# Graph layer: gated edge messages summed per destination node, then normalized

A Trainium2 kernel in raw Bass, and a series of changes to it. Each change is traced through the code, then its result is given.

Edges are handled in steps of four columns of 128: 33 list groups, whose running sums go along each partition, and 16 near groups, whose sums are made by matmuls with 0/1 matrices. In each step gpsimd gathers source rows (and, for list groups, destination rows) by indirect DMA into rings of four slots, sync loads the edge attributes, and the tensor engine transposes them and runs the two layers. The vector engine adds biases and forms the sums, while the scalar engine applies ReLU, the sigmoid gate and part of the normalization. Finished list rows lie in `stash`, 14 groups deep, until gpsimd scatters them to `out`; near blocks and plain node chunks are stored by sync. Semaphores order everything, with transfers awaited at their full counts, and a slower `general` path runs when the flag `unsorted` is set.

## The inputs

The reference program's inputs, by name, type and shape:

~~~text
x: float32 [100000, 128]
src: int32 [25000]
dst: int32 [25000]
edge_attr_128: float32 [25000, 128]
edge_weight1: float32 [25000, 1]
L0_gnn_W1: float32 [384, 128]
L0_gnn_b1: float32 [128]
L0_gnn_W2: float32 [128, 128]
L0_gnn_b2: float32 [128]
L0_gnn_Wa: float32 [129, 1]
L0_gnn_ba: float32 [1]
~~~

## The kernel

This version passes the check below. Parts that the changes do not touch are left out, as marked.

~~~python
from contextlib import ExitStack
import concourse.bass as bass
from concourse import mybir
from concourse.alu_op_type import AluOpType as ALU
ACT = mybir.ActivationFunctionType
F32 = mybir.dt.float32
I32 = mybir.dt.int32
AX_X = mybir.AxisListType.X
P = 128
EPS = 1e-5
FAR = 1 << 20
G = 4
RING = 4
SLOTS = 6
TRIO = 3
ROWS = 11
STATS = 6
DT = 64
DG = DT // G
LISTS = 3
LT = 44
LG = LT // G
E0 = DT * P
LIST_E = LT * P
HEAD_T = 8
NB = 91
ND = NB * P
CHUNK = ROWS * P
KG = (1, 1, 1, 1, 2, 2, 2, 2, 2, 2, 3, 3, 3, 3, 3, 4)
KA = (1, 2, 2, 2, 2, 3, 3, 3, 3, 3, 4, 4, 4, 4, 4, 4)
LOW = 48
FINAL = {15: 91, 14: 91, 13: 70, 12: 70, 11: 70, 10: 70, 9: 37, 8: 37, 7: 37, 6: 37,
         5: 14, 4: 14, 3: 14, 2: 4, 1: 4, 0: 4}
V_LOW = 77
LIST_CHUNKS = (15, 39, 63)
S_, D_ = "list", "near"
STEPS = (
# ... lines 38 to 43 left out
K = len(STEPS)
STEP_OF = {at: k for k, at in enumerate(STEPS)}
SCATTERS = {15: (0, 1), 18: (2, 3), 21: (4, 5), 24: (6, 7), 27: (8, 9), 29: (10,),
            32: (11, 12), 35: (13, 14), 38: (15, 16), 41: (17, 18), 44: (19, 20), 46: (21,),
            48: tuple(range(22, 33))}
STASH_G = 14
NEAR_OUT = {4: (77, 91), 5: (70, 77), 13: (59, 70), 14: (48, 59), 15: (37, 48), 19: (26, 37),
            20: (14, 26), 23: (4, 14), 25: (0, 4)}
NEAR_BATCHES = tuple(sorted(NEAR_OUT))
BATCHES = 26
HEAD_STEP = {l: STEP_OF[(S_, LG * (l + 1) - 1)] + 1 for l in range(LISTS)}
TAIL_STEP = {l: STEP_OF[(S_, LG * l)] + 1 for l in range(1, LISTS)}
V_STEP = 7
ACT_ROWS = (7, 7, 8)
NEAR_ACT = 6
BESIDE = 8
SSTEPS = 13
RSQRT_BITS = 0x5F3759DF
def near_number(g):
    return DG - 1 - g
def step_near(n):
    return STEP_OF[(D_, DG - 1 - n)]
def is_list(k):
    return 0 <= k < K and STEPS[k][0] == S_
def is_near(k):
    return 0 <= k < K and STEPS[k][0] == D_
def half_of(n, widths):
    return 8 * (n % 2) if widths[DG - 1 - n] <= 2 else 0
def before_in_buffer(n, widths):
    alone = n == 0 or widths[DG - 1 - n] > 2 or widths[DG - n] > 2
    return n if alone else n - 1
def sum_uses():
    uses = []
    for k in range(K + 1):
        if is_near(k - 1):
            uses += [(D_, near_number(STEPS[k - 1][1]), j) for j in range(G)]
        if k == V_STEP:
            uses.append(("v",))
        for l in range(LISTS):
            if k == TAIL_STEP.get(l):
                uses.append(("tail", l))
            if k == HEAD_STEP[l]:
                uses.append(("head", l))
    return {u: i for i, u in enumerate(uses)}
USE = sum_uses()
USES = list(USE)
EXTRAS = [u for u in USES if u[0] != D_]
def list_groups_of(b):
    return [STEPS[k - 1][1] for k in (2 * b - 1, 2 * b) if is_list(k - 1)]
# ... lines 93 to 104 left out
COLS = [columns(b)[0] for b in range(BATCHES)]
WIDTH = [columns(b)[1] for b in range(BATCHES)]
WIDEST = max(WIDTH)
NEAR_IN = {0: (76, 91), 1: (62, 76), 2: (48, 62), 6: (32, 48), 8: (16, 32), 10: (0, 16)}
NEAR_PIECES = 3
ADDED_BEFORE = {4: 2, 5: 2, 13: 6, 14: 6, 15: 6, 19: 10, 20: 10, 23: 13, 25: 16}
def stats_of(b):
    return (TRIO if "nodes" in COLS[b] else 0) + len(list_groups_of(b)) + (b in NEAR_OUT)
STATS_BEFORE = [sum(stats_of(b) for b in range(n)) for n in range(BATCHES + 1)]
def build(nc, x, src, dstw, attr, conf, W1, b1, W2, b2, Wa, ba, out):
    N, F = x.shape
    T = src.shape[1]
    assert src.shape[0] == P and F == P and T == DT + LISTS * LT
    CHUNKS = -(-(N - ND) // CHUNK)
    assert CHUNKS == 63
    REST_P = (N - ND - (CHUNKS - 1) * CHUNK) // ROWS
    assert (CHUNKS - 1) * CHUNK + REST_P * ROWS == N - ND
    ROOT = float(F) ** 0.5
    with ExitStack() as ctx:
        def sb(name, shape, dt=F32):
            return ctx.enter_context(nc.sbuf_tensor(name, shape, dt))
        def psum(name, shape):
            return ctx.enter_context(nc.psum_tensor(name, shape, F32))
        def sem(name):
            return ctx.enter_context(nc.semaphore(name))
        def sems(name, n):
            return [sem(f"{name}{i}") for i in range(n)]
# ... lines 132 to 144 left out
        lin_const = sb("lin_const", [P, 1])
        src_list = sb("src_list", [P, LISTS, LT], I32)
        dst_list = sb("dst_list", [P, LISTS, LT], I32)
        src_near = sb("src_near", [P, DT], I32)
        row_idx = sb("row_idx", [P, LISTS, LT], I32)
        keep = sb("keep", [P, LISTS, LT])
        is_head = sb("is_head", [P, LISTS, LT])
        lin = sb("lin", [P, T])
        node_of = sb("node_of", [P, DT, 4])
# ... lines 154 to 158 left out
        iota = sb("iota", [P, 4 * P])
        rows_src = sb("rows_src", [P, RING, G, F])
        rows_dst = sb("rows_dst", [P, RING, G, F])
        attr_in = sb("attr_in", [P, RING, G, F])
        near_dst = sb("near_dst", [P, 2, G * P], I32)
        near_x = sb("near_x", [P, 16, F])
# ... lines 165 to 168 left out
        weight = sb("weight", [P, 2, G])
        raw = sb("raw", [P, 2, G, F])
        logit = sb("logit", [P, 2, G])
        gated = sb("gated", [P, 2, G, F])
        acc = sb("acc", [P, 2, G, F])
        head = sb("head", [P, 2, F])
        tail = sb("tail", [P, 2, F])
        stash = sb("stash", [P, STASH_G * G, F])
        near = sb("near", [P, NB, F])
        nodes = sb("nodes", [P, SLOTS, ROWS, F])
        stats = sb("stats", [P, 2, WIDEST, STATS])
        sc_calc = sb("sc_calc", [P, 5, WIDEST])
        sc = sb("sc", [P, 2, 2, WIDEST])
        early = stash[:].rearrange("p t f -> p (t f)")
        def at(offset, n, dt=F32):
            t = early[:, offset:offset + n]
            return t if dt is F32 else t.bitcast(dt)
        LW = LISTS * (LT + 2)
        dst_win = at(0, LW, I32).rearrange("p (l w) -> p l w", l=LISTS)
        dst_f = at(256, LW).rearrange("p (l w) -> p l w", l=LISTS)
        skip = at(512, LISTS * LT).rearrange("p (l t) -> p l t", l=LISTS)
        long_head = at(768, LISTS * (LT - HEAD_T))
        long_sum = at(900, 4)
        dst_all = at(1024, T + 2, I32)
# ... lines 193 to 195 left out
        near_rows_f = at(2304, 2 * P)
        conf_list = at(2816, LISTS * LT).rearrange("p (l t) -> p l t", l=LISTS)
        w2_turned = at(3072, P)
        firsts = at(3328, DT + 1, I32)
# ... lines 200 to 237 left out
        line = nc.dram_tensor("line", (P * T + 2,), I32, kind="Internal").ap()
        sums_by_node = nc.dram_tensor("sums_by_node", (N, F), F32, kind="Internal").ap()
# ... lines 240 to 243 left out
        def msg(j):
            return msg_ps[:, j // 2, (j % 2) * 256:(j % 2) * 256 + F + 1]
# ... lines 246 to 318 left out
        any_idx_ready = sem("any_idx_ready")
        any_got = sem("any_got")
        any_turn_ps = sem("any_turn_ps")
        any_turned = sem("any_turned")
# ... lines 323 to 337 left out
        block = ctx.enter_context(nc.Block())
        def wait(eng, semaphore, value):
            if value > 0:
                eng.wait_ge(semaphore, value)
        def chunk_parts(c):
            return REST_P if c == CHUNKS - 1 else P
        def chunk_of(view, c):
            n = chunk_parts(c)
            return view[ND + c * CHUNK:ND + c * CHUNK + n * ROWS].rearrange("(p r) f -> p r f", p=n)
        def chunk_of_batch(b, i):
            c = TRIO * b + i
            return c if 0 <= b and c < CHUNKS else None
        def blocks_of(view, low, high):
            return view[low * P:high * P].rearrange("(b p) f -> p b f", p=P)
        def runs(flat, first, width):
            return bass.AP(flat.tensor, first, [[LT, P], [LIST_E, LISTS], [1, width]])
        def list_slot(i):
            return (i % STASH_G) * G
        def table(t, i):
            return t[:, i // LG, (i % LG) * G:(i % LG) * G + G]
        def column(t, i, j):
            return t[:, i // LG, (i % LG) * G + j:(i % LG) * G + j + 1]
        def attr_of(k):
            kind, i = STEPS[k]
            if kind == D_:
                return attr[i * G * P:(i + 1) * G * P].rearrange("(j p) f -> p j f", p=P)
            first = E0 + (i // LG) * LIST_E
            runs_of = attr[first:first + LIST_E].rearrange("(p t) f -> p t f", p=P)
            return runs_of[:, (i % LG) * G:(i % LG) * G + G]
        @block.sync
        def _(sp):
# ... lines 369 to 374 left out
            def load_nodes(c):
                n = chunk_parts(c)
                sp.dma_start(nodes[0:n, c % SLOTS], chunk_of(x, c)).then_inc(x_landed[c % SLOTS], 16)
            def load_attr(k):
                sp.dma_start(attr_in[:, k % RING], attr_of(k)).then_inc(attr_landed[k % RING], 16)
            sp.dma_start(near_rows[0:DT, P:2 * P].bitcast(I32), src_flat[0:E0].rearrange("(t e) -> t e", e=P)
                         ).then_inc(near_in, 16)
# ... lines 382 to 407 left out
            def load_near_dst(n):
                g = DG - 1 - n
                wait(sp, pick_ready, n - 1)
                sp.dma_start(near_dst[:, n % 2, :], bass.AP(line.tensor, 1 + g * G * P, [[0, P], [1, G * P]])
                             ).then_inc(near_dst_landed[n % 2], 16)
# ... lines 413 to 424 left out
            def store_nodes(c):
                u, nth = c % SLOTS, c // SLOTS + 1
                n = chunk_parts(c)
                sp.wait_ge(act_normed[u], nth)
                sp.wait_ge(dve_normed[u], nth)
                sp.dma_start(chunk_of(out, c), nodes[0:n, u]).then_inc(stored[u], 16)
            def reload_nodes(c):
                wait(sp, stored[c % SLOTS], 16 * (c // SLOTS))
                load_nodes(c)
            def store_near(b):
                q = NEAR_BATCHES.index(b)
                low, high = NEAR_OUT[b]
                sp.wait_ge(near_act_normed, q + 1)
                sp.wait_ge(near_dve_normed, q + 1)
                sp.dma_start(blocks_of(out, low, high), near[:, low:high, :]).then_inc(near_stored[q], 16)
            load_near_dst(0)
            load_near_dst(1)
            for c in (1, 2):
                load_nodes(c)
            for k in range(1, RING):
                load_attr(k)
            load_near_x(0)
            def load_near(k):
                if k not in NEAR_IN:
                    return
                low, high = NEAR_IN[k]
                sp.dma_start(near[:, low:high, :], blocks_of(x, low, high)).then_inc(near_landed[low < LOW], 16)
            for k in range(K + 2):
                if k + RING < K:
                    sp.wait_ge(turned_ps_ready, 3 * (k + 1))
                    load_attr(k + RING)
                if is_near(k + 3) and near_number(STEPS[k + 3][1]) > 1:
                    load_near_dst(near_number(STEPS[k + 3][1]))
                if is_near(k + 2) and k > 0:
                    load_near_x(near_number(STEPS[k + 2][1]))
                if k % 2 == 0:
# ... lines 461 to 493 left out
                general(sp)
            sp.nop()
        @block.gpsimd
        def _(pool):
            pool.memset(ident[:], 0.0).then_inc(pool_const, 1)
            pool.memset(shift[:], 0.0).then_inc(pool_const, 1)
            pool.memset(corner[:], 0.0).then_inc(pool_const, 1)
            pool.memset(upper[:], 1.0).then_inc(pool_const, 1)
            pool.memset(ones_all[:], 1.0).then_inc(pool_const, 1)
            pool.wait_ge(pool_const, 5)
            pool.affine_select(out=ident[:], in_=ident[:], compare_op=ALU.not_equal, fill=1.0, base=0,
                               pattern=[[-1, P]], channel_multiplier=1).then_inc(pool_const, 1)
            pool.affine_select(out=upper[:], in_=upper[:], compare_op=ALU.is_gt, fill=0.0, base=0,
                               pattern=[[1, P]], channel_multiplier=-1).then_inc(pool_const, 1)
            pool.affine_select(out=shift[:], in_=shift[:], compare_op=ALU.not_equal, fill=1.0, base=-1,
                               pattern=[[-1, P]], channel_multiplier=1).then_inc(pool_const, 1)
            pool.affine_select(out=corner[:], in_=corner[:], compare_op=ALU.not_equal, fill=1.0, base=1 - P,
                               pattern=[[-1, P]], channel_multiplier=1).then_inc(pool_const, 1)
            def gather_src(k):
                kind, i = STEPS[k]
                if k >= RING:
                    pool.wait_ge(turned_ps_ready, 3 * (k - RING) + 1)
                idx = table(src_list, i) if kind == S_ else src_near[:, i * G:(i + 1) * G]
                for j in range(G):
                    pool.indirect_dma_start(
                        out=rows_src[:, k % RING, j, :], out_offset=None, in_=x[:, :],
                        in_offset=bass.IndirectOffsetOnAxis(ap=idx[:, j:j + 1], axis=0),
                    ).then_inc(src_got[k % RING], 16)
            def gather_dst(i):
                if i >= RING:
                    pool.wait_ge(stashed, i - RING + 1)
                for j in range(G):
                    pool.indirect_dma_start(
                        out=rows_dst[:, i % RING, j, :], out_offset=None, in_=x[:, :],
                        in_offset=bass.IndirectOffsetOnAxis(ap=column(dst_list, i, j), axis=0),
                    ).then_inc(dst_got[i % RING], 16)
            def scatter(i):
                pool.wait_ge(out_ready, i + 1)
                for j in range(G):
                    pool.indirect_dma_start(
                        out=out[:, :], out_offset=bass.IndirectOffsetOnAxis(ap=column(row_idx, i, j), axis=0),
                        in_=stash[:, list_slot(i) + j, :], in_offset=None, bounds_check=last_node, oob_is_err=False,
                    ).then_inc(scattered[i % STASH_G], 16)
            last_node = pool.to_reg(N - 1)
            pool.wait_ge(src_in, 16)
            gather_src(0)
            gather_src(1)
            pool.wait_ge(dst_idx_ready, 1)
            gather_dst(0)
            gather_dst(1)
            for k in range(2, K):
                if k == 2:
                    pool.wait_ge(near_idx_ready, 1)
                gather_src(k)
                if is_list(k):
                    gather_dst(STEPS[k][1])
                for i in SCATTERS.get(k, ()):
                    if i in (0, 11, 22):
                        for u in range(SLOTS):
                            pool.wait_ge(stored[u], 16 * len(range(u, LIST_CHUNKS[i // LG], SLOTS)))
                    if i == 0:
                        pool.wait_ge(list_ready, 2)
                        pool.wait_ge(near_stored[0], 16)
                    scatter(i)
            for g in range(STASH_G):
                pool.wait_ge(scattered[g], 16 * G * len(range(g, LISTS * LG, STASH_G)))
            for q in range(len(NEAR_BATCHES)):
                pool.wait_ge(near_stored[q], 16)
            def get(to, source, idx, semaphore):
                pool.indirect_dma_start(
                    out=to, out_offset=None, in_=source[:, :],
                    in_offset=bass.IndirectOffsetOnAxis(ap=idx, axis=0)).then_inc(semaphore, 16)
            def put(to, idx, rows_, semaphore):
                pool.indirect_dma_start(
                    out=to[:, :], out_offset=bass.IndirectOffsetOnAxis(ap=idx, axis=0),
                    in_=rows_, in_offset=None, bounds_check=N - 1, oob_is_err=False).then_inc(semaphore, 16)
            def general():
                pool.sem_inc(any_start, 1)
                pool.wait_ge(any_cleared, 16 * (CHUNKS + 1))
                with pool.Fori(1, T + 1) as nth:
                    pool.wait_ge(pool_const, 9)
                    pool.wait_ge(any_idx_ready, nth)
                    get(rows_src[:, 0, 0, :], x, any_src[:, 0:1], any_got)
                    get(rows_dst[:, 0, 0, :], x, any_get[:, 0:1], any_got)
                    get(g_sum, sums_by_node, any_get[:, 0:1], any_got)
                    pool.wait_ge(pool_const, 9)
                    pool.wait_ge(any_new, nth)
                    put(sums_by_node, any_put[:, 0:1], g_new, any_put_done)
                    pool.wait_ge(any_put_done, nth * 16)
                    pool.sem_inc(any_start, 1)
                with pool.Fori(1, T + 1) as nth:
                    pool.wait_ge(pool_const, 9)
                    pool.wait_ge(all_idx_ready, nth)
                    get(g_sum, sums_by_node, any_get[:, 0:1], all_got)
                    get(g_x, x, any_get[:, 0:1], all_got)
                    pool.wait_ge(pool_const, 9)
                    pool.wait_ge(all_ready, nth)
                    put(out, any_put[:, 0:1], g_out, all_written)
                pool.wait_ge(all_written, 16 * T)
            pool.wait_ge(flag_ready, 1)
            with pool.If(pool.value_load(unsorted[0:1, 0:1], min_val=0, max_val=1) > 0):
                general()
            pool.nop()
        @block.scalar
        def _(act):
            def turn(k):
                for c in range(3):
                    act.wait_ge(turned_ps_ready, 3 * k + c + 1)
                    act.activation(turned[:, k % 2, c], turn_ps[:, c], ACT.Copy).then_inc(turned_ready, 1)
            def relu(k):
                act.wait_ge(hid_ps_ready, k + 1)
                act.activation(hid[:, k % 2], hid_ps[:], ACT.Relu, bias=b1_col[:, 0:1]).then_inc(hid_ready, 1)
            def gates(k):
                act.wait_ge(logit_ready, k + 1)
                act.activation(weight[:, k % 2], logit[:, k % 2], ACT.Sigmoid).then_inc(weight_ready, 1)
                act.wait_ge(raw_ready, k + 1)
                act.wait_ge(weight_ready, k + 1)
                for j in range(G):
                    act.activation(gated[:, k % 2, j, :], raw[:, k % 2, j, :], ACT.Copy,
                                   scale=weight[:, k % 2, j:j + 1]).then_inc(gated_ready, 1)
            def norm(row, b, col, parts=P):
                return act.activation(row, row, ACT.Identity, scale=sc[0:parts, b % 2, 0, col:col + 1],
                                      bias=sc[0:parts, b % 2, 1, col:col + 1])
            def norm_chunk(b, i):
                c = chunk_of_batch(b, i)
                if c is None:
                    return
                act.wait_ge(scale_ready, 2 * (b + 1))
                n = chunk_parts(c)
                for r in range(ACT_ROWS[i]):
                    last = norm(nodes[0:n, c % SLOTS, r, :], b, COLS[b]["nodes"] + i * ROWS + r, n)
                last.then_inc(act_normed[c % SLOTS], 1)
            def norm_list(b, i):
                act.wait_ge(scale_ready, 2 * (b + 1))
                for j in range(G):
                    row = stash[:, list_slot(i) + j, :]
                    last = norm(row, b, COLS[b][i] + j)
                last.then_inc(out_ready, 1)
            def norm_near(b):
                act.wait_ge(scale_ready, 2 * (b + 1))
                low, high = NEAR_OUT[b]
                for r in range(min(NEAR_ACT, high - low)):
                    last = norm(near[:, low + r, :], b, COLS[b]["near"] + r)
                last.then_inc(near_act_normed, 1)
            act.wait_ge(consts_in, 16 * 8)
            turn(0)
            for k in range(K + 3):
# ... lines 641 to 659 left out
                else:
                    for i in list_groups_of(b)[1:]:
                        norm_list(b, i)
                    act.sem_inc(scale_free, 1)
            def general():
                with act.Fori(1, T + 1) as nth:
                    act.wait_ge(any_turn_ps, nth)
                    for c in range(3):
                        last = act.activation(turned[:, 0, c, 0:P], turn_ps[:, c, 0:P], ACT.Copy)
                    last.then_inc(any_turned, 1)
                    act.wait_ge(any_hid_ps, nth)
                    act.activation(hid[:, 0, 0:P], hid_ps[:, 0:P], ACT.Relu, bias=b1_col[:, 0:1]).then_inc(any_hid, 1)
                    act.wait_ge(any_raw, nth)
                    act.activation(any_weight[:], g_raw[:, F:F + 1], ACT.Sigmoid, bias=any_lin[:, 0:1]
                                   ).then_inc(any_weighed, 1)
                    act.wait_ge(any_weighed, nth)
                    act.activation(g_gated, g_raw[:, 0:F], ACT.Copy, scale=any_weight[:, 0:1]).then_inc(any_gated, 1)
            act.wait_ge(flag_ready, 1)
            with act.If(act.value_load(unsorted[0:1, 0:1], min_val=0, max_val=1) > 0):
                general()
            act.nop()
        @block.tensor
        def _(pe):
# ... lines 683 to 700 left out
            def turn(k):
                kind, i = STEPS[k]
                s = k % RING
                pe.wait_ge(src_got[s], 16 * G * (k // RING + 1))
                for j in range(G):
                    last = pe.transpose(turn_ps[:, 0, j * P:(j + 1) * P], rows_src[:, s, j, :], ident[:])
                last.then_inc(turned_ps_ready, 1)
                if kind == S_:
                    pe.wait_ge(dst_got[i % RING], 16 * G * (i // RING + 1))
                    for j in range(G):
                        last = pe.transpose(turn_ps[:, 1, j * P:(j + 1) * P], rows_dst[:, i % RING, j, :], ident[:])
                else:
                    n = near_number(i)
# ... lines 714 to 721 left out
                last.then_inc(turned_ps_ready, 1)
                pe.wait_ge(attr_landed[s], 16 * (k // RING + 1))
                for j in range(G):
                    last = pe.transpose(turn_ps[:, 2, j * P:(j + 1) * P], attr_in[:, s, j, :], ident[:])
                last.then_inc(turned_ps_ready, 1)
            def hidden(k):
                pe.wait_ge(turned_ready, 3 * k + 3)
                for c in range(3):
                    last = pe.matmul(hid_ps[:], w1[:, c, :], turned[:, k % 2, c, :], start=(c == 0), stop=(c == 2))
                last.then_inc(hid_ps_ready, 1)
            def messages(k):
                pe.wait_ge(hid_ready, k + 1)
                if k == 0:
                    pe.wait_ge(lin_ready, 2)
                for j in range(G):
                    last = pe.matmul(msg(j), hid[:, k % 2, j * P:(j + 1) * P], w2x[:], start=True, stop=True)
                last.then_inc(msg_ready, 1)
            def bank_free(use):
                if use < 2:
                    return
                kind, *which = USES[use - 2]
                if kind == D_:
                    pe.wait_ge(near_added, G * which[0] + which[1] + 1)
                else:
                    pe.wait_ge(extra_taken, EXTRAS.index(USES[use - 2]) + 1)
            def sum_near(k):
# ... lines 748 to 751 left out
                for j in range(G):
# ... lines 753 to 755 left out
                    for w in range(width):
                        b = first + j * width + w
                        last = pe.matmul(sum_ps[:, use % 2, w * P:(w + 1) * P], place[:, b * P:(b + 1) * P],
                                         gated[:, k % 2, j, :], start=True, stop=True)
                    last.then_inc(sum_ready, 1)
            def sum_v():
                use = USE[("v",)]
                bank_free(use)
                pe.wait_ge(head_ready, HEAD_T)
                pe.matmul(sum_ps[:, use % 2, 0:F], v_match[:], head[0:1, 0, :], start=True, stop=True
                          ).then_inc(sum_ready, 1)
            def sum_tail(l):
                use = USE[("tail", l)]
                bank_free(use)
                pe.wait_ge(tail_saved, l)
                pe.matmul(sum_ps[:, use % 2, 0:F], corner[:], tail[:, l - 1, :], start=True, stop=True
                          ).then_inc(sum_ready, 1)
            def sum_head(l):
                use = USE[("head", l)]
                bank_free(use)
                pe.wait_ge(head_ready, HEAD_T * (l + 1))
                pe.matmul(sum_ps[:, use % 2, 0:F], shift[:], head[:, l % 2, :], start=True, stop=True
                          ).then_inc(sum_ready, 1)
            turn(0)
            for k in range(K + 1):
# ... lines 781 to 787 left out
                if k == V_STEP:
                    sum_v()
                for l in range(LISTS):
                    if k == TAIL_STEP.get(l):
                        sum_tail(l)
                    if k == HEAD_STEP[l]:
# ... lines 794 to 798 left out
            def general():
                with pe.Fori(1, T + 1) as nth:
                    pe.wait_ge(any_got, nth * 48)
                    pe.wait_ge(any_attr, nth * 16)
                    pe.transpose(turn_ps[:, 0, 0:P], rows_src[:, 0, 0, :], ident[:])
                    pe.transpose(turn_ps[:, 1, 0:P], rows_dst[:, 0, 0, :], ident[:])
                    pe.transpose(turn_ps[:, 2, 0:P], attr_in[:, 0, 0, :], ident[:]).then_inc(any_turn_ps, 1)
                    pe.wait_ge(any_turned, nth)
# ... lines 807 to 819 left out
        def _(dve):
            done = [0]
            def step(ins):
                done[0] += 1
                ins.then_inc(prep, 1)
            def settle():
                dve.wait_ge(prep, done[0])
# ... lines 827 to 923 left out
            dve.wait_ge(conf_in, 16)
            dve.tensor_scalar(lin[:, 0:LISTS * LT], conf_list.rearrange("p l t -> p (l t)"), wa_conf[:, 0:1],
                              lin_const[:, 0:1], ALU.mult, ALU.add).then_inc(lin_ready, 1)
            dve.tensor_scalar(lin[:, LISTS * LT:T], msg_ps[:, 1, 2 * DT:3 * DT], wa_conf[:, 0:1],
                              lin_const[:, 0:1], ALU.mult, ALU.add).then_inc(lin_ready, 1)
            dve.wait_ge(spread_ps, 1)
# ... lines 930 to 954 left out
                def then(ins, wait_=True):
                    n[0] += 1
                    ins.then_inc(sem_, 1)
                    if wait_:
                        do([row for row in [next(others, None)] if row])
                        dve.wait_ge(sem_, base + n[0])
# ... lines 961 to 978 left out
            def stat_rows(b, some):
                return [(stat_row, b, i, r) for i in some if chunk_of_batch(b, i) is not None for r in range(ROWS)]
            def norm_rows(b, some):
                return [(norm_row, b, i, r) for i in some if chunk_of_batch(b, i) is not None
                        for r in range(ACT_ROWS[i], ROWS)]
            def do(some):
                for row, b, i, r in some:
                    row(b, i, r)
            def stat_row(b, i, r):
                c = chunk_of_batch(b, i)
                u, n = c % SLOTS, chunk_parts(c)
                if r == 0:
                    dve.wait_ge(x_landed[u], 16 * (c // SLOTS + 1))
                ins = dve.bn_stats(stats[0:n, b % 2, COLS[b]["nodes"] + i * ROWS + r, :], nodes[0:n, u, r, :])
                if r == ROWS - 1:
                    ins.then_inc(stat_ready, 1)
            def norm_row(b, i, r):
                c = chunk_of_batch(b, i)
                u, n = c % SLOTS, chunk_parts(c)
                if r == ACT_ROWS[i]:
                    dve.wait_ge(scale_ready, 2 * (b + 1))
                col = COLS[b]["nodes"] + i * ROWS + r
                ins = dve.tensor_scalar(nodes[0:n, u, r, :], nodes[0:n, u, r, :], sc[0:n, b % 2, 0, col:col + 1],
                                        sc[0:n, b % 2, 1, col:col + 1], ALU.mult, ALU.add)
                if r == ROWS - 1:
                    ins.then_inc(dve_normed[u], 1)
            def list_stats(i, b):
                dve.wait_ge(stashed, i + 1)
                for j in range(G):
                    last = dve.bn_stats(stats[:, b % 2, COLS[b][i] + j, :], stash[:, list_slot(i) + j, :])
                last.then_inc(stat_ready, 1)
            def near_stats(b):
                low_, high_ = NEAR_OUT[b]
                dve.wait_ge(near_added, G * ADDED_BEFORE[b])
                dve.wait_ge(v_added, 1)
                for r in range(high_ - low_):
                    last = dve.bn_stats(stats[:, b % 2, COLS[b]["near"] + r, :], near[:, low_ + r, :])
                last.then_inc(stat_ready, 1)
            def near_norm_rows(b):
                if b not in NEAR_OUT:
                    return []
                low_, high_ = NEAR_OUT[b]
                return [(near_norm_row, b, high_, r) for r in range(low_ + NEAR_ACT, high_)]
            def near_norm_row(b, high_, r):
                low_ = NEAR_OUT[b][0]
                if r == low_ + NEAR_ACT:
                    dve.wait_ge(scale_ready, 2 * (b + 1))
                col = COLS[b]["near"] + r - low_
                ins = dve.tensor_scalar(near[:, r, :], near[:, r, :], sc[:, b % 2, 0, col:col + 1],
                                        sc[:, b % 2, 1, col:col + 1], ALU.mult, ALU.add)
                if r == high_ - 1:
                    ins.then_inc(near_dve_normed, 1)
            def near_norms(b):
                assert not near_norm_rows(b)
                dve.wait_ge(scale_ready, 2 * (b + 1))
                dve.sem_inc(near_dve_normed, 1)
            def batch_scales(b, beside):
                n = STATS_BEFORE[b + 1]
                dve.wait_ge(stat_ready, n)
                wait(dve, scale_free, b - 1)
                if not WIDTH[b]:
                    do(beside)
                    dve.sem_inc(scale_step, SSTEPS)
                    dve.sem_inc(scale_ready, 2)
                    return
                scales(stats[:, b % 2, 0:WIDTH[b], :], sc_calc[:, :, 0:WIDTH[b]], sc[:, b % 2, :, 0:WIDTH[b]], scale_step, SSTEPS * b,
                       scale_ready, beside)
            def sum_list(k, beside):
                i = STEPS[k][1]
                l, a = i // LG, i % 2
                base = G * i
                dve.wait_ge(gated_ready, G * k + 1)
                for j in range(G):
                    t = (i % LG) * G + j
                    dve.wait_ge(gated_ready, G * k + j + 1)
                    wait(dve, acc_ready, base + j)
                    if i == 0 and t == 0:
                        dve.tensor_copy(acc[:, a, j, :], gated[:, k % 2, j, :]).then_inc(acc_ready, 1)
                    elif t == 0:
                        use = USE[("tail", l)]
                        dve.wait_ge(sum_ready, use + 1)
                        dve.scalar_tensor_tensor(acc[:, a, j, :], sum_ps[:, use % 2, 0:F], column(keep, i, j),
                                                 gated[:, k % 2, j, :], ALU.mult, ALU.add).then_inc(acc_ready, 1)
                        dve.wait_ge(acc_ready, base + j + 1)
                        dve.sem_inc(extra_taken, 1)
                    else:
                        prev_acc = acc[:, a, j - 1, :] if j else acc[:, 1 - a, G - 1, :]
                        dve.scalar_tensor_tensor(acc[:, a, j, :], prev_acc, column(keep, i, j), gated[:, k % 2, j, :],
                                                 ALU.mult, ALU.add).then_inc(acc_ready, 1)
                    if t < HEAD_T:
                        heads = HEAD_T * l + t
                        if t == 0:
                            dve.tensor_scalar(head[:, l % 2, :], gated[:, k % 2, j, :], column(is_head, i, j), None, ALU.mult
                                              ).then_inc(head_ready, 1)
                        else:
                            dve.wait_ge(head_ready, heads)
                            dve.scalar_tensor_tensor(head[:, l % 2, :], gated[:, k % 2, j, :], column(is_head, i, j),
                                                     head[:, l % 2, :], ALU.mult, ALU.add).then_inc(head_ready, 1)
                    do(beside[len(beside) * j // G:len(beside) * (j + 1) // G])
                dve.wait_ge(acc_ready, base + G)
                if i % LG == LG - 1 and l < LISTS - 1:
                    dve.tensor_copy(tail[:, l, :], acc[:, a, G - 1, :]).then_inc(tail_saved, 1)
                if i >= STASH_G:
                    dve.wait_ge(scattered[i % STASH_G], 16 * G * (i // STASH_G))
                rows_ = stash[:, list_slot(i):list_slot(i) + G, :]
                if i % LG < LG - 1:
                    dve.tensor_tensor(rows_, acc[:, a], rows_dst[:, i % RING], ALU.add).then_inc(stashed, 1)
                else:
                    last_row = stash[:, list_slot(i) + G - 1, :]
                    use = USE[("head", l)]
                    dve.tensor_tensor(rows_, acc[:, a], rows_dst[:, i % RING], ALU.add).then_inc(head_step, 1)
                    dve.wait_ge(head_step, l + 1)
                    dve.wait_ge(sum_ready, use + 1)
                    dve.tensor_tensor(last_row, last_row, sum_ps[:, use % 2, 0:F], ALU.add).then_inc(stashed, 1)
                    dve.wait_ge(stashed, i + 1)
                    dve.sem_inc(extra_taken, 1)
            def sum_near(k, beside):
                g = STEPS[k][1]
                n, width = near_number(g), KA[g]
                blocks = [dve.value_load(block_row[0:1, g * G + j:g * G + j + 1], min_val=0, max_val=NB - width)
                          for j in range(G)]
                if n == 0:
                    dve.wait_ge(near_landed[0], 16 * NEAR_PIECES)
                if n == 2:
                    dve.wait_ge(near_landed[1], 16 * NEAR_PIECES)
                for j in range(G):
                    use = USE[(D_, n, j)]
                    dve.wait_ge(sum_ready, use + 1)
                    wait(dve, near_added, G * n + j)
# ... lines 1108 to 1111 left out
            def make_pick(k):
                g = STEPS[k][1]
                n, width, at_ = near_number(g), KG[g], half_of(near_number(g), KG)
                done_ = before_in_buffer(n, KG)
                if done_:
                    dve.wait_ge(turned_ps_ready, 3 * step_near(done_ - 1) + 2)
                dve.wait_ge(near_dst_landed[n % 2], 16 * (n // 2 + 1))
                to = pick[:, at_ * P:(at_ + G * width) * P].rearrange("p (j w e) -> p j w e", j=G, w=width)
                edges = near_dst[:, n % 2, :].rearrange("p (j u e) -> p j u e", j=G, u=1).to_broadcast([P, G, width, P])
                ids = node_of[:, g * G:(g + 1) * G, 0:width].unsqueeze(3).to_broadcast([P, G, width, P])
                dve.tensor_tensor(to, edges, ids, ALU.is_equal).then_inc(pick_ready, 1)
            def make_place(k):
                g = STEPS[k][1]
                n, width, at_ = near_number(g), KA[g], half_of(near_number(g), KA)
                done_ = before_in_buffer(n, KA)
                if done_:
                    dve.wait_ge(sum_ready, USE[(D_, done_ - 1, G - 1)] + 1)
                for j in range(G):
                    t = g * G + j
                    b = at_ + j * width
                    last = dve.tensor_scalar(place[:, b * P:(b + width) * P], iota[:, 0:width * P], in_block[:, t:t + 1],
                                             None, ALU.is_equal)
                last.then_inc(place_ready, 1)
            def add_bias(k):
                kind, i = STEPS[k]
                first = (LISTS * LT if kind == D_ else 0) + i * G
                dve.wait_ge(msg_ready, k + 1)
                if k == 0:
                    dve.wait_ge(lin_ready, 2)
                dve.tensor_tensor(logit[:, k % 2].rearrange("p (a b f) -> p a b f", a=2, b=2), msgs[:, :, :, F:F + 1],
                                  lin[:, first:first + G].rearrange("p (a b f) -> p a b f", a=2, b=2), ALU.add
                                  ).then_inc(logit_ready, 1)
                dve.tensor_tensor(raw[:, k % 2].rearrange("p (a b) f -> p a b f", a=2), msgs[:, :, :, 0:F],
                                  b2_all[:, 0:F].unsqueeze(1).unsqueeze(1).to_broadcast([P, 2, 2, F]), ALU.add).then_inc(raw_ready, 1)
            def add_v():
                use = USE[("v",)]
                v_block = dve.value_load(block_row[0:1, DT:DT + 1], min_val=0, max_val=NB - 1)
                dve.wait_ge(sum_ready, use + 1)
                dve.wait_ge(near_added, G * 2)
                window = near[:, bass.ds(v_block, 1), :]
                dve.tensor_tensor(window, window, sum_ps[:, use % 2, 0:F].rearrange("p (w f) -> p w f", w=1), ALU.add
                                  ).then_inc(v_added, 1)
                dve.wait_ge(v_added, 1)
                dve.sem_inc(extra_taken, 1)
            settle()
            do(stat_rows(0, (0,)))
            make_pick(2)
            for k in range(K + 3):
                b = (k + 1) // 2
                if k % 2:
                    rows_now = norm_rows(b - 1, (0, 1)) + stat_rows(b, (0,))
# ... lines 1163 to 1188 left out
                if b - 1 == BATCHES - 1:
                    near_norms(b - 1)
                if (k % 2 == 0 or k == K) and b < BATCHES and k <= K:
                    if b in NEAR_OUT:
                        near_stats(b)
# ... lines 1194 to 1196 left out
                if k < K:
                    add_bias(k)
                if is_near(k + 2) and k > 0:
                    make_pick(k + 2)
            def general():
# ... lines 1202 to 1211 left out
                with dve.Fori(1, T + 1) as nth:
# ... lines 1213 to 1216 left out
                    dve.tensor_copy(any_src[:], g_src[:, bass.ds(nth - 1, 1)]).then_inc(any_step, 1)
                    dve.tensor_scalar(any_get[:], dst_of, float(N - 1), None, ALU.min).then_inc(any_step, 1)
                    dve.wait_ge(any_step, nth * 8)
                    dve.sem_inc(any_idx_ready, 1)
# ... lines 1221 to 1232 left out
                    dve.tensor_tensor(g_raw, msg(0), b2_all[:], ALU.add).then_inc(any_raw, 1)
                    dve.wait_ge(any_got, nth * 48)
                    dve.wait_ge(any_sum_ps, nth)
                    dve.tensor_tensor(g_new, g_sum, sum_ps[:, 1, 0:P], ALU.add).then_inc(any_new, 1)
                dve.wait_ge(any_start, T + 1)
                with dve.Fori(1, T + 1) as nth:
                    dve.tensor_scalar(any_get[:], g_dst_f[:, bass.ds(nth, 1)], float(N - 1), None, ALU.min
                                      ).then_inc(all_step, 1)
                    dve.wait_ge(all_step, nth * (SSTEPS + 3) - (SSTEPS + 2))
# ... lines 1242 to 1257 left out
def kernel(x, src, dst, edge_attr_128, edge_weight1, L0_gnn_W1, L0_gnn_b1, L0_gnn_W2, L0_gnn_b2, L0_gnn_Wa,
# ... lines 1259 to 1262 left out
    N, F = x.shape
    E = src.shape[0]
    T = -(-E // (P * G)) * G
# ... lines 1266 to 1279 left out
    args = [nc.dram_tensor(n, a.shape, mybir.dt.from_np(a.dtype), kind="ExternalInput").ap()
            for n, a in arrays.items()]
    out = nc.dram_tensor("out", (N, F), F32, kind="ExternalOutput").ap()
# ... lines 1283 to 1286 left out
~~~

## The check

Each version is built for the chip and then run in the instruction-level simulator with its race detector on. The run must end, and the outputs must be finite and agree with the reference within bounds. A version can fail by a data race (a PSUM bank conflict among them), a semaphore race, a deadlock, NaN or inf, wrong values, a read of memory that it has not written, or a refusal by the build. The simulator fills memory that was never written with NaN and refuses most reads of bytes that still belong to an earlier tile.

## Change 1, to the kernel above

This one passes the check and is taken as given; a later change starts from it.

~~~diff
--- before.py
+++ after.py
@@ -12,6 +12,9 @@
 G = 4
 RING = 4
 SLOTS = 6
+PAUSE = 8
+HELD = 2
+LAST = 6
 TRIO = 3
 ROWS = 11
 STATS = 6
@@ -509,6 +512,12 @@
                                pattern=[[-1, P]], channel_multiplier=1).then_inc(pool_const, 1)
             pool.affine_select(out=corner[:], in_=corner[:], compare_op=ALU.not_equal, fill=1.0, base=1 - P,
                                pattern=[[-1, P]], channel_multiplier=1).then_inc(pool_const, 1)
+            begun = [0]
+            def pause(landed, value):
+                begun[0] += G
+                if begun[0] >= PAUSE:
+                    begun[0] = 0
+                    pool.wait_ge(landed, value - 16 * HELD)
             def gather_src(k):
                 kind, i = STEPS[k]
                 if k >= RING:
~~~

## Change 2, to the kernel above

~~~diff
--- before.py
+++ after.py
@@ -12,6 +12,7 @@
 G = 4
 RING = 4
 SLOTS = 6
+PAUSE = 2
 TRIO = 3
 ROWS = 11
 STATS = 6
@@ -509,24 +510,37 @@
                                pattern=[[-1, P]], channel_multiplier=1).then_inc(pool_const, 1)
             pool.affine_select(out=corner[:], in_=corner[:], compare_op=ALU.not_equal, fill=1.0, base=1 - P,
                                pattern=[[-1, P]], channel_multiplier=1).then_inc(pool_const, 1)
+            groups = [0]
+            group_before = []
+            def pause(j):
+                if j == G // 2 and groups[0] % PAUSE == PAUSE - 1:
+                    landed, value = group_before[-1]
+                    pool.wait_ge(landed, value)
+            def group_begun(landed, value):
+                groups[0] += 1
+                group_before.append((landed, value))
             def gather_src(k):
                 kind, i = STEPS[k]
                 if k >= RING:
                     pool.wait_ge(turned_ps_ready, 3 * (k - RING) + 1)
                 idx = table(src_list, i) if kind == S_ else src_near[:, i * G:(i + 1) * G]
                 for j in range(G):
+                    pause(j)
                     pool.indirect_dma_start(
                         out=rows_src[:, k % RING, j, :], out_offset=None, in_=x[:, :],
                         in_offset=bass.IndirectOffsetOnAxis(ap=idx[:, j:j + 1], axis=0),
                     ).then_inc(src_got[k % RING], 16)
+                group_begun(src_got[k % RING], 16 * G * (k // RING + 1))
             def gather_dst(i):
                 if i >= RING:
                     pool.wait_ge(stashed, i - RING + 1)
                 for j in range(G):
+                    pause(j)
                     pool.indirect_dma_start(
                         out=rows_dst[:, i % RING, j, :], out_offset=None, in_=x[:, :],
                         in_offset=bass.IndirectOffsetOnAxis(ap=column(dst_list, i, j), axis=0),
                     ).then_inc(dst_got[i % RING], 16)
+                group_begun(dst_got[i % RING], 16 * G * (i // RING + 1))
             def scatter(i):
                 pool.wait_ge(out_ready, i + 1)
                 for j in range(G):
@@ -534,6 +548,7 @@
                         out=out[:, :], out_offset=bass.IndirectOffsetOnAxis(ap=column(row_idx, i, j), axis=0),
                         in_=stash[:, list_slot(i) + j, :], in_offset=None, bounds_check=last_node, oob_is_err=False,
                     ).then_inc(scattered[i % STASH_G], 16)
+                group_begun(scattered[i % STASH_G], 16 * G * (i // STASH_G + 1))
             last_node = pool.to_reg(N - 1)
             pool.wait_ge(src_in, 16)
             gather_src(0)
~~~

The change records each group of gathers and scatters in `group_before` and, halfway through a gather group at odd `groups[0]`, makes gpsimd wait for the preceding group. Two things are to be checked: whether `group_before[-1]` always holds the full count of a group whose four transfers are already issued, and whether the added waits leave every engine able to reach the increments that gpsimd needs.

`group_begun` is called after the loop `for j in range(G)`, so `group_before[-1]` names a group whose four transfers are issued. Its value is all that was issued on that semaphore so far: 64 for each group that has used `src_got[k % RING]`, and likewise for `dst_got` and for the 14 of `scattered`. In the first group `groups[0]` is 0 and nothing waits. In `gather_src(1)` it is 1, and after two transfers gpsimd waits for `src_got[0]` at 64. The group in progress counts on another semaphore, in the next slot or another array, so only the whole preceding group meets the wait.

The Trainium skill's page "DMA: Bandwidth & Descriptors" states that DMA engines do not wait on semaphores; the issuing sequencer does. The awaited group passed any wait of its own, on `turned_ps_ready`, `stashed` or `out_ready`, before it was issued, so it completes with no further help from any engine. gpsimd then goes on in its old order, and every increment it owes arrives, only later. No circle can close.

Verdict: it passes the check.

Result: the version passed the check.

## Change 3, on top of change 1

~~~diff
--- before.py
+++ after.py
@@ -528,6 +528,7 @@
                         out=rows_src[:, k % RING, j, :], out_offset=None, in_=x[:, :],
                         in_offset=bass.IndirectOffsetOnAxis(ap=idx[:, j:j + 1], axis=0),
                     ).then_inc(src_got[k % RING], 16)
+                pause(src_got[k % RING], 16 * G * (k // RING + 1))
             def gather_dst(i):
                 if i >= RING:
                     pool.wait_ge(stashed, i - RING + 1)
@@ -536,6 +537,7 @@
                         out=rows_dst[:, i % RING, j, :], out_offset=None, in_=x[:, :],
                         in_offset=bass.IndirectOffsetOnAxis(ap=column(dst_list, i, j), axis=0),
                     ).then_inc(dst_got[i % RING], 16)
+                pause(dst_got[i % RING], 16 * G * (i // RING + 1))
             def scatter(i):
                 pool.wait_ge(out_ready, i + 1)
                 for j in range(G):
@@ -543,6 +545,8 @@
                         out=out[:, :], out_offset=bass.IndirectOffsetOnAxis(ap=column(row_idx, i, j), axis=0),
                         in_=stash[:, list_slot(i) + j, :], in_offset=None, bounds_check=last_node, oob_is_err=False,
                     ).then_inc(scattered[i % STASH_G], 16)
+                if i < LISTS * LG - LAST:
+                    pause(scattered[i % STASH_G], 16 * G * (i // STASH_G + 1))
             last_node = pool.to_reg(N - 1)
             pool.wait_ge(src_in, 16)
             gather_src(0)
~~~

The change calls `pause` after each group of `gather_src`, `gather_dst` and, except for the last `LAST` groups, `scatter`, so every second group waits at `value - 16 * HELD`. Two things are to be checked: whether every awaited count comes from transfers that gpsimd has already issued, and whether waiting for part of `src_got`, `dst_got` or `scattered` is sound in any order of the group's completions.

Every call of `pause` stands after its loop `for j in range(G)`, so four transfers of 16 are already issued when gpsimd waits. For `gather_src(k)` the semaphore `src_got[k % RING]` goes to 64 for each group that has used the slot, `16 * G * (k // RING + 1)` in all, and the wait asks for 32 less. `dst_got` over 4 slots and `scattered` over 14 count the same way, so each awaited count is reached.

`gather_src(0)` brings `begun[0]` to 4 and `gather_src(1)` brings it to 8, before any destination gather. There gpsimd waits for `src_got[1]` at 64 - 32 = 32, with four transfers in flight on that one semaphore. By the Trainium skill's page "DMA: Bandwidth & Descriptors", a transfer's engines each post their own +1, and transfers on one semaphore fill each other's counts. Any two of the four, or shares of all, can satisfy the wait: a semaphore race. A chip would not be harmed, because the tensor engine's `turn` still waits for the full 64 before it reads `rows_src`.

Verdict: it fails with a semaphore race.

Result: the version failed with a semaphore race.

~~~text
SemaphoreRace: Pool (I-1610) waits for semaphore $128 src_got1 >= 32, which can be met by Pool (I-1599) (incremented it to 16), Pool (I-1602) (incremented it to 32) and also by Pool (I-1605) (incremented it to 48), Pool (I-1608) (incremented it to 64): on hardware the wait may pass after either.
~~~

## Change 4, to the kernel above

~~~diff
--- before.py
+++ after.py
@@ -12,6 +12,7 @@
 G = 4
 RING = 4
 SLOTS = 6
+PAUSE = 2
 TRIO = 3
 ROWS = 11
 STATS = 6
@@ -509,31 +510,46 @@
                                pattern=[[-1, P]], channel_multiplier=1).then_inc(pool_const, 1)
             pool.affine_select(out=corner[:], in_=corner[:], compare_op=ALU.not_equal, fill=1.0, base=1 - P,
                                pattern=[[-1, P]], channel_multiplier=1).then_inc(pool_const, 1)
+            groups = [0]
+            latest = [None, 0, 0]
+            def pause(j):
+                landed, value, behind = latest
+                if j == behind and groups[0] % PAUSE == PAUSE - 1:
+                    pool.wait_ge(landed, value)
+            def group_begun(landed, value, behind):
+                groups[0] += 1
+                latest[:] = landed, value, behind
             def gather_src(k):
                 kind, i = STEPS[k]
                 if k >= RING:
                     pool.wait_ge(turned_ps_ready, 3 * (k - RING) + 1)
                 idx = table(src_list, i) if kind == S_ else src_near[:, i * G:(i + 1) * G]
                 for j in range(G):
+                    pause(j)
                     pool.indirect_dma_start(
                         out=rows_src[:, k % RING, j, :], out_offset=None, in_=x[:, :],
                         in_offset=bass.IndirectOffsetOnAxis(ap=idx[:, j:j + 1], axis=0),
                     ).then_inc(src_got[k % RING], 16)
+                group_begun(src_got[k % RING], 16 * G * (k // RING + 1), 2)
             def gather_dst(i):
                 if i >= RING:
                     pool.wait_ge(stashed, i - RING + 1)
                 for j in range(G):
+                    pause(j)
                     pool.indirect_dma_start(
                         out=rows_dst[:, i % RING, j, :], out_offset=None, in_=x[:, :],
                         in_offset=bass.IndirectOffsetOnAxis(ap=column(dst_list, i, j), axis=0),
                     ).then_inc(dst_got[i % RING], 16)
+                group_begun(dst_got[i % RING], 16 * G * (i // RING + 1), 2)
             def scatter(i):
                 pool.wait_ge(out_ready, i + 1)
                 for j in range(G):
+                    pause(j)
                     pool.indirect_dma_start(
                         out=out[:, :], out_offset=bass.IndirectOffsetOnAxis(ap=column(row_idx, i, j), axis=0),
                         in_=stash[:, list_slot(i) + j, :], in_offset=None, bounds_check=last_node, oob_is_err=False,
                     ).then_inc(scattered[i % STASH_G], 16)
+                group_begun(scattered[i % STASH_G], 16 * G * (i // STASH_G + 1), 1)
             last_node = pool.to_reg(N - 1)
             pool.wait_ge(src_in, 16)
             gather_src(0)
~~~

The change adds a `pause` before each transfer of the gathers and scatters, which in every second group waits for the preceding group, after two transfers if that was a gather group and one if a scatter group. Two things are to be checked: whether `latest` holds a full count whose transfers are all issued, and whether a wait inside `scatter` delays no gather on which its own release depends.

`latest` starts as `[None, 0, 0]`, and `groups[0]` is 0 throughout the first group, so `groups[0] % PAUSE` is not 1 and `None` is never waited on. From then on `group_begun` replaces all three entries only after a group's four transfers are issued. The value equals all that was issued on that semaphore: for `scattered[0]` it is 64 after `scatter(0)` and 128 after `scatter(14)`. The group in progress counts elsewhere, since `scatter(i + 1)` uses the next of 14 semaphores and a gather uses the next of 4 or another array. Only the complete preceding group can meet the wait.

In `scatter` the wait `pool.wait_ge(out_ready, i + 1)` comes before the first `pause(j)`. The added wait follows after two transfers behind a gather or one behind a scatter. It names transfers that are already with the DMA engines, which hold no waits. Later gathers in gpsimd's order add nothing to the awaited count, so they are delayed but never needed. Among scatters 22 to 32 too, back to back at step 48, the added wait names only the group before.

Verdict: it passes the check.

Result: the version passed the check.

## Change 5, on top of change 4

~~~diff
--- before.py
+++ after.py
@@ -544,7 +544,6 @@
             def scatter(i):
                 pool.wait_ge(out_ready, i + 1)
                 for j in range(G):
-                    pause(j)
                     pool.indirect_dma_start(
                         out=out[:, :], out_offset=bass.IndirectOffsetOnAxis(ap=column(row_idx, i, j), axis=0),
                         in_=stash[:, list_slot(i) + j, :], in_offset=None, bounds_check=last_node, oob_is_err=False,
~~~

The change removes the `pause(j)` call from `scatter`, while scatter groups still count in `groups` and still set `latest` through `group_begun`. Two things are to be checked: whether every reuse of `stash` and every write to `out` is ordered by waits other than that `pause`, and whether the waits left in the gathers name a group whose four transfers are all issued.

`sum_list` writes into an earlier group's `stash` slot only for `i >= STASH_G`, and first waits for `scattered[i % STASH_G]` at `16 * G * (i // STASH_G)`. Group 14 thus overwrites slot 0 after `scattered[0]` has reached 64, all four transfers of `scatter(0)`. `scatter(i)` itself reads after `out_ready` has reached `i + 1`, raised by the last activation of `norm_list`. Before scatters 0, 11 and 22 gpsimd waits on every `stored[u]` for the chunks below 15, 39 and 63, and before scatter 0 also on `near_stored[0]`. At the end it waits for each `scattered[g]` in full, 192 or 128. None of these waits is the removed call.

In `scatter`, `group_begun` still follows the loop, so `latest` holds a count whose four transfers are issued. A gather at odd `groups[0]` waits for it after one transfer behind a scatter and after two behind a gather, while its own transfers count on another semaphore. A scatter at odd `groups[0]` now passes without this wait and then replaces `latest`. Every wait that `pause` still makes is met by issued transfers alone.

Verdict: it passes the check.

Result: the version passed the check.

## Change 6, to the kernel above

~~~diff
--- before.py
+++ after.py
@@ -1078,15 +1078,13 @@
                 dve.wait_ge(acc_ready, base + G)
                 if i % LG == LG - 1 and l < LISTS - 1:
                     dve.tensor_copy(tail[:, l, :], acc[:, a, G - 1, :]).then_inc(tail_saved, 1)
-                if i >= STASH_G:
-                    dve.wait_ge(scattered[i % STASH_G], 16 * G * (i // STASH_G))
                 rows_ = stash[:, list_slot(i):list_slot(i) + G, :]
                 if i % LG < LG - 1:
-                    dve.tensor_tensor(rows_, acc[:, a], rows_dst[:, i % RING], ALU.add).then_inc(stashed, 1)
+                    dve.tensor_tensor(rows_, acc[:, a], rows_, ALU.add).then_inc(stashed, 1)
                 else:
                     last_row = stash[:, list_slot(i) + G - 1, :]
                     use = USE[("head", l)]
-                    dve.tensor_tensor(rows_, acc[:, a], rows_dst[:, i % RING], ALU.add).then_inc(head_step, 1)
+                    dve.tensor_tensor(rows_, acc[:, a], rows_, ALU.add).then_inc(head_step, 1)
                     dve.wait_ge(head_step, l + 1)
                     dve.wait_ge(sum_ready, use + 1)
                     dve.tensor_tensor(last_row, last_row, sum_ps[:, use % 2, 0:F], ALU.add).then_inc(stashed, 1)
@@ -1141,7 +1139,7 @@
                 dve.tensor_tensor(logit[:, k % 2].rearrange("p (a b f) -> p a b f", a=2, b=2), msgs[:, :, :, F:F + 1],
                                   lin[:, first:first + G].rearrange("p (a b f) -> p a b f", a=2, b=2), ALU.add
                                   ).then_inc(logit_ready, 1)
-                dve.tensor_tensor(raw[:, k % 2].rearrange("p (a b) f -> p a b f", a=2), msgs[:, :, :, 0:F],
+                dve.tensor_tensor(gated[:, k % 2].rearrange("p (a b) f -> p a b f", a=2), msgs[:, :, :, 0:F],
                                   b2_all[:, 0:F].unsqueeze(1).unsqueeze(1).to_broadcast([P, 2, 2, F]), ALU.add).then_inc(raw_ready, 1)
             def add_v():
                 use = USE[("v",)]
~~~

The change makes `sum_list` add `acc` to the rows in `stash` instead of `rows_dst`, drops its wait on `scattered`, and makes `add_bias` write `gated` instead of `raw`. Two things are to be checked: whether the `stash` slot holds group `i`'s destination rows, with no earlier scatter still reading it, when `sum_list` uses it, and whether `gates` reads a buffer that `add_bias` has written.

`gather_dst(i)` still writes `out=rows_dst[:, i % RING, j, :]`, and no printed line puts destination rows into `stash`. `sum_list` would therefore add whatever the slot holds: at `i` = 14, the normalized rows of group 0. The wait on `scattered[0]` at 64, the full count of `scatter(0)`, whose transfers read the same slot, is gone from `sum_list`. The `stash` place does not hold, in its values.

`add_bias(0)` now writes `gated[:, 0]` and raises `raw_ready` to 1. `gates(0)` finds `logit_ready`, `weight_ready` and `raw_ready` met and reads `raw[:, k % 2, j, :]`, that is `raw[:, 0, 0, :]`, which no printed line of the main loop writes any more. This is a read of unwritten memory, and on a chip stale bytes would become the messages. It is met before the fault in `stash`, because `sum_list` starts with `dve.wait_ge(gated_ready, G * k + 1)` and only the activations in `gates` raise `gated_ready`.

Verdict: it reads memory that it has not written, or goes out of bounds.

Result: the version read memory that it had not written, or went out of bounds.

~~~text
RuntimeError: Attempt to read data for sbuf tensor raw (id: 44) accessed memory that's uninitialized
~~~
